# A change to a kernel

A Trainium2 kernel in Tile for eight cores. Each change is traced through the code before it is run; then its result is given, and at the end why.

## The inputs

From the reference program:

~~~python
kernel_name = 'mk_seq_postln_d1_jaxref_r4_67778f'
~~~

The reference program's inputs, by name, type and shape, before any split over the cores:

~~~text
L0_attn_x: bfloat16 [8, 512, 256]
L0_attn_Wqkv: bfloat16 [256, 768]
L0_attn_Wo: bfloat16 [256, 256]
L0_attn_bo: bfloat16 [256]
L0_ffn_ln1_w: bfloat16 [256]
L0_ffn_ln1_b: bfloat16 [256]
L0_ffn_w_qkv: bfloat16 [256, 768]
L0_ffn_w_proj: bfloat16 [256, 256]
L0_ffn_ln2_w: bfloat16 [256]
L0_ffn_ln2_b: bfloat16 [256]
L0_ffn_gate_w: bfloat16 [256, 8]
L0_ffn_gate_b: bfloat16 [8]
L0_ffn_w1: bfloat16 [8, 256, 1024]
L0_ffn_w2: bfloat16 [8, 1024, 256]
~~~

## The kernel

This version passes the check below.

~~~python
import math
import numpy as np
import concourse.bass as bass
from concourse import mybir
from concourse.kernels.custom_comms.mesh import tile_mesh_allgather_device
A = mybir.ActivationFunctionType
ALU = mybir.AluOpType
AX = mybir.AxisListType
BF = mybir.dt.bfloat16
FP = mybir.dt.float16
F32 = mybir.dt.float32
I32 = mybir.dt.int32
U16 = mybir.dt.uint16
T, D, H, HD, E, HID = 512, 256, 16, 16, 8, 1024
NT = T // 128
PAD = 8192
CORES = ("core_a", "core_b", "hbm")
def input_shard_spec():
    return {"L0_attn_x": (CORES, None, None)}
def _tables():
    half = HD // 2
    inv = 1.0 / 10000.0 ** (np.arange(half, dtype=np.float32) / np.float32(half))
    ang = np.arange(T, dtype=np.float32)[None, :] * inv[:, None]
    c, s = np.cos(ang), np.sin(ang)
    ct = np.concatenate([c, c], 0)
    st = np.concatenate([-s, s], 0)
    return np.tile(ct, (8, 1)).astype(np.float32), np.tile(st, (8, 1)).astype(np.float32)
def kernel(tc, ins, outs):
    nc = tc.nc
    ct_np, st_np = _tables()
    p = np.arange(128)
    blk = (p[:, None] // 16 == p[None, :] // 16).astype(np.float32)
    tri = (p[:, None] < p[None, :]).astype(np.float32)
    eye = np.eye(128, dtype=np.float32)
    mask = np.stack([(p // 16) % 2 == 0, (p // 16) % 2 == 1], 1).astype(np.float32)
    cst = np.concatenate([ct_np, st_np], 1)
    rope_d = nc.inline_tensor(cst.astype(mybir.dt.np(BF)), name="rope_d")
    mats_d = nc.inline_tensor(np.concatenate([eye, blk, tri], 1).astype(mybir.dt.np(BF)), name="mats_d")
    eyef_d = nc.inline_tensor(np.concatenate([eye, mask, p[:, None], p[:, None] // 16 == np.arange(8)[None, :], np.tile(2.0 * np.arange(8) * T / 2 + PAD / 2 - 1, (128, 1)), (p[:, None] % 16 == p[None, :] % 16) * 2.0], 1).astype(np.float32), name="eyef_d")
    iot = np.arange(T, dtype=np.float32)
    iota_d = nc.inline_tensor(np.tile(iot, (128, 1)).astype(np.float16), name="iota_d")
    eyeh_d = nc.inline_tensor(eye.astype(np.float16), name="eyeh_d")
    with tc.sbuf_pool(name="w", bufs=1) as wp, tc.sbuf_pool(name="a", bufs=1) as ap, tc.sbuf_pool(name="r", bufs=3) as rp:
        x = wp.tile([128, NT, D], BF, name="x")
        nc.sync.dma_start(out=x[:], in_=ins["L0_attn_x"][0].rearrange("(t p) d -> p t d", p=128))
        mats = wp.tile([128, 3, 128], BF, name="mats")
        nc.scalar.dma_start(out=mats[:], in_=mats_d[:].rearrange("p (a b) -> p a b", a=3))
        identb, blkones, trib = mats[:, 0, :], mats[:, 1, :], mats[:, 2, :]
        wqkv = wp.tile([128, 2, 3 * D], BF, name="wqkv")
        nc.sync.dma_start(out=wqkv[:], in_=ins["L0_attn_Wqkv"][:, :].rearrange("(k p) n -> p k n", p=128))
        rope = wp.tile([128, 2, T], BF, name="rope")
        nc.scalar.dma_start(out=rope[:], in_=rope_d[:].rearrange("p (a b) -> p a b", a=2))
        eyef = wp.tile([128, 147 + 128], F32, name="eyef")
        nc.scalar.dma_start(out=eyef[:], in_=eyef_d[:])
        identf = eyef[:, 0:128]
        eoff = eyef[:, 139:147]
        lmod = eyef[:, 147:275]
        eyeh = wp.tile([128, 128], FP, name="eyeh")
        nc.scalar.dma_start(out=eyeh[:], in_=eyeh_d[:])
        wo = wp.tile([128, 2, D], BF, name="wo")
        nc.sync.dma_start(out=wo[:], in_=ins["L0_attn_Wo"][:, :].rearrange("(k p) n -> p k n", p=128))
        bo = wp.tile([1, D], BF, name="bo")
        nc.sync.dma_start(out=bo[:], in_=ins["L0_attn_bo"][:].rearrange("(o n) -> o n", o=1))
        wqkv2 = wp.tile([128, 2, 3 * D], BF, name="wqkv2")
        nc.sync.dma_start(out=wqkv2[:], in_=ins["L0_ffn_w_qkv"][:, :].rearrange("(k p) n -> p k n", p=128))
        wpj = wp.tile([128, 2, D], BF, name="wpj")
        nc.sync.dma_start(out=wpj[:], in_=ins["L0_ffn_w_proj"][:, :].rearrange("(k p) n -> p k n", p=128))
        lnb = wp.tile([128, 4, 2], BF, name="lnb")
        for i, n in enumerate(("ln1_w", "ln1_b", "ln2_w", "ln2_b")):
            nc.gpsimd.dma_start(out=lnb[:, i, :], in_=ins["L0_ffn_" + n][:].rearrange("(k p) -> p k", p=128), allow_slow_non_contiguous=True) if False else None
        lnrow = wp.tile([8, 128], BF, name="lnrow")
        for i, n in enumerate(("ln1_w", "ln1_b", "ln2_w", "ln2_b")):
            nc.sync.dma_start(out=lnrow[2 * i:2 * i + 2, :], in_=ins["L0_ffn_" + n][:].rearrange("(k p) -> k p", p=128))
        gw = wp.tile([128, 2, E], BF, name="gw")
        nc.sync.dma_start(out=gw[:], in_=ins["L0_ffn_gate_w"][:, :].rearrange("(k p) n -> p k n", p=128))
        gb = wp.tile([1, E], BF, name="gb")
        nc.sync.dma_start(out=gb[:], in_=ins["L0_ffn_gate_b"][:].rearrange("(o n) -> o n", o=1))
        iota = wp.tile([128, T], FP, name="iota")
        nc.sync.dma_start(out=iota[:], in_=iota_d[:])
        w1 = wp.tile([128, E, 2, HID], BF, name="w1")
        w2 = wp.tile([128, E, 8, D], BF, name="w2")
        for e in range(E):
            nc.sync.dma_start(out=w1[:, e], in_=ins["L0_ffn_w1"][e].rearrange("(k p) h -> p k h", p=128))
            nc.sync.dma_start(out=w2[:, e], in_=ins["L0_ffn_w2"][e].rearrange("(k p) h -> p k h", p=128))
        nc.scalar.preload_act_table_set("natural_log_exp_and_others")
        onesr = wp.tile([1, 128], BF, name="onesr")
        nc.vector.memset(onesr[:], 1.0)
        onesb = wp.tile([128, 128], BF, name="onesb")
        nc.vector.memset(onesb[:], 1.0)
        onesh = wp.tile([128, 128], FP, name="onesh")
        nc.vector.memset(onesh[:], 1.0)
        onesf = wp.tile([1, 128], F32, name="onesf")
        nc.vector.memset(onesf[:], 1.0)
        EPS = 1e-5
        eps = wp.tile([128, 3], F32, name="eps")
        nc.vector.memset(eps[:, 0:1], 1e-6)
        nc.vector.memset(eps[:, 1:2], EPS)
        nc.vector.memset(eps[:, 2:3], EPS * EPS)
        vaug1 = wp.tile([128, NT, H, 17], BF, name="vaug1")
        nc.gpsimd.memset(vaug1[:], 1.0)
        vaug2 = wp.tile([128, NT, H, 17], FP, name="vaug2")
        nc.gpsimd.memset(vaug2[:], 1.0)
        wsw = wp.tile([128, 2, 32, 2, 8], BF, name="wsw")
        wv4 = wqkv[:, :, 0:512].rearrange("p k (h c i) -> p k h c i", c=2, i=8)
        for k in range(2):
            nc.vector.tensor_copy(wsw[:, k, :, 0, :], wv4[:, k, :, 1, :])
            nc.vector.tensor_copy(wsw[:, k, :, 1, :], wv4[:, k, :, 0, :])
        wsw2 = wsw[:].rearrange("p k h c i -> p k (h c i)")
        rsum = ap.tile([128, 2, NT, H], F32, name="rsum")
        def attention(psp, pmp, KT, QT, V, O, ai):
            for m in range(2):
                for par in range(2):
                    P = []
                    for kt in range(NT):
                        P.append(atp.tile([128, 4, T], BF, tag="P", name="P", bufs=8))
                        for u in range(2):
                            s = psp.tile([128, 2, T], F32, tag="s", name="s")
                            for j in range(2):
                                g = 2 * u + j
                                r = slice(32 * g, 32 * g + 32)
                                nc.tensor.matmul(s[:, j, :], KT[m][r, kt * 128:(kt + 1) * 128], QT[m][par][r, :], start=True, stop=True)
                            nc.scalar.activation(P[kt][:, 2 * u:2 * u + 2, :], s[:], A.Exp, scale=0.25)
                    av = pmp.tile([128, NT, 4, 17], F32, tag="m", name="av")
                    for t in range(NT):
                        for g in range(4):
                            h = m * 8 + 2 * g + par
                            for kt in range(NT):
                                nc.tensor.matmul(av[:, t, g, :], P[kt][:, g, t * 128:(t + 1) * 128], V[:, kt, h, :], start=(kt == 0), stop=(kt == NT - 1))
                    den = rsum[:, ai].rearrange("p t (m g c) -> p t m g c", m=2, c=2)[:, :, m, :, par]
                    nc.vector.tensor_copy(den, av[:, :, :, 16])
                    rec = rp.tile([128, NT, 4], F32, tag="rec", name="rec")
                    nc.vector.reciprocal(rec[:], den)
                    Ov = O[:].rearrange("p t (m g c i) -> p t m g c i", m=2, c=2, i=16)
                    for t in range(NT):
                        nc.vector.tensor_tensor(Ov[:, t, m, :, par, :], av[:, t, :, 0:16], rec[:, t, :].unsqueeze(2).to_broadcast([128, 4, 16]), ALU.mult)
        def ln_rs(mv, scale, eps_ap, name):
            l = rp.tile([128, 1], F32, tag="lnl", name="lnl")
            nc.scalar.activation(l[:], mv[:, 1:2], A.Ln, bias=eps_ap, scale=scale)
            r = rp.tile([128, 1], F32, tag=name, name=name)
            nc.scalar.activation(r[:], l[:], A.Exp, scale=-0.5)
            return r
        def stats(src):
            st = rp.tile([128, 6], F32, tag="st", name="st")
            nc.vector.bn_stats(st[:], src)
            mv = rp.tile([128, 2], F32, tag="mv", name="mv")
            nc.vector.bn_aggr(mv[:], st[:])
            return mv
        def norm(out, src, mv, r):
            nc.vector.tensor_scalar(out, src, mv[:, 0:1], r[:], ALU.subtract, ALU.mult)
        at_cm = tc.sbuf_pool(name="at", bufs=1)
        atp = at_cm.__enter__()
        x1 = atp.tile([128, NT, D], F32, name="x1")
        x2 = ap.tile([128, NT, D], F32, name="x2")
        x3 = ap.tile([128, NT, D], F32, name="x3")
        z2 = ap.tile([128, NT, D], F32, name="z2")
        z2h = ap.tile([128, NT, D], BF, name="z2h")
        lnc = ap.tile([128, 8], F32, name="lnc")
        hT = atp.tile([128, 2, T], FP, name="hT")
        with tc.psum_pool(name="ps", bufs=3) as psp, tc.psum_pool(name="pm", bufs=2) as pmp:
            def misc(shape, dt=F32):
                return pmp.tile(shape, dt, tag="m", name="m")
            xT = atp.tile([128, 2, T], BF, name="xT")
            for k in range(2):
                m_ = misc([128, NT, 128], BF)
                for t in range(NT):
                    nc.tensor.transpose(m_[:, t, :], x[:, t, k * 128:(k + 1) * 128], identb)
                nc.vector.tensor_copy(xT[:, k, :], m_[:].rearrange("p a b -> p (a b)"))
            m_ = misc([128, 8], BF)
            nc.tensor.transpose(m_[:], lnrow[:], mats[0:8, 0, 0:8])
            nc.vector.tensor_copy(lnc[:], m_[:])
            KT, QT = [], []
            for m in range(2):
                for s_ in range(2):
                    off = (1 - s_) * 256 + m * 128
                    ps = psp.tile([128, 2, T], F32, tag="s", name="s")
                    for k in range(2):
                        nc.tensor.matmul(ps[:, 0, :], wqkv[:, k, off:off + 128], xT[:, k, :], start=(k == 0), stop=(k == 1))
                    for k in range(2):
                        nc.tensor.matmul(ps[:, 1, :], wsw2[:, k, off:off + 128], xT[:, k, :], start=(k == 0), stop=(k == 1))
                    tt = rp.tile([128, 2, T], BF, tag="tt", name="tt")
                    nc.vector.tensor_tensor(tt[:], ps[:], rope[:], ALU.mult)
                    q = rp.tile([128, T], BF, tag="q", name="q")
                    nc.vector.tensor_tensor(q[:], tt[:, 0, :], tt[:, 1, :], ALU.add)
                    sq = rp.tile([128, T], BF, tag="sq", name="sq")
                    nc.vector.tensor_tensor(sq[:], q[:], q[:], ALU.mult)
                    ms = misc([128, T])
                    nc.tensor.matmul(ms[:], blkones, sq[:], start=True, stop=True)
                    l = rp.tile([128, T], F32, tag="l", name="l")
                    nc.scalar.activation(l[:], ms[:], A.Ln, bias=eps[:, 0:1])
                    rr = rp.tile([128, T], BF, tag="rr", name="rr")
                    nc.scalar.activation(rr[:], l[:], A.Exp, scale=-0.5)
                    if s_ == 0:
                        kt_ = atp.tile([128, T], BF, name=f"k1_{m}")
                        nc.vector.tensor_tensor(kt_[:], q[:], rr[:], ALU.mult)
                        KT.append(kt_)
                    else:
                        qq = []
                        for par in range(2):
                            q_ = atp.tile([128, T], BF, name=f"q1_{m}{par}")
                            nc.vector.scalar_tensor_tensor(q_[:], q[:], eyef[:, 128 + par:129 + par], rr[:], ALU.mult, ALU.mult)
                            qq.append(q_)
                        QT.append(qq)
                if m == 0:
                    for t in range(NT):
                        mv_ = misc([128, D])
                        for k in range(2):
                            nc.tensor.matmul(mv_[:], xT[:, k, t * 128:(t + 1) * 128], wqkv[:, k, 512:768], start=(k == 0), stop=(k == 1))
                        nc.vector.tensor_copy(vaug1[:, t, :, 0:16], mv_[:].rearrange("p (h i) -> p h i", h=H))
            O1 = atp.tile([128, NT, D], BF, name="O1")
            attention(psp, pmp, KT, QT, vaug1, O1, 0)
            for t in range(NT):
                mo = misc([128, 2, 128], BF)
                for k in range(2):
                    nc.tensor.transpose(mo[:, k, :], O1[:, t, k * 128:(k + 1) * 128], identb)
                oT = rp.tile([128, 2, 128], BF, tag="oT", name="oT")
                nc.vector.tensor_copy(oT[:], mo[:])
                u = misc([128, D])
                for k in range(2):
                    nc.tensor.matmul(u[:], oT[:, k, :], wo[:, k, :], start=(k == 0), stop=False)
                nc.tensor.matmul(u[:], identb, x[:, t, :], start=False, stop=False)
                nc.tensor.matmul(u[:], onesr[:], bo[:], start=False, stop=True)
                mv = stats(u[:])
                r1 = ln_rs(mv, 1.0, eps[:, 1:2], "r1")
                r2 = ln_rs(mv, 1.0 + EPS, eps[:, 2:3], "r2")
                norm(x1[:, t, :], u[:], mv, r1)
                z = rp.tile([128, D], FP, tag="z", name="z")
                norm(z[:], u[:], mv, r2)
                mz = misc([128, 2, 128], FP)
                for k in range(2):
                    nc.tensor.transpose(mz[:, k, :], z[:, k * 128:(k + 1) * 128], eyeh[:])
                for k in range(2):
                    nc.vector.tensor_scalar(hT[:, k, t * 128:(t + 1) * 128], mz[:, k, :], lnc[:, k:k + 1], lnc[:, 2 + k:3 + k], ALU.mult, ALU.add)
                mv_ = misc([128, D])
                for k in range(2):
                    nc.tensor.matmul(mv_[:], hT[:, k, t * 128:(t + 1) * 128], wqkv2[:, k, 512:768], start=(k == 0), stop=(k == 1))
                nc.vector.tensor_copy(vaug2[:, t, :, 0:16], mv_[:].rearrange("p (h i) -> p h i", h=H))
            KT, QT = [], []
            for m in range(2):
                ps = psp.tile([128, 2, T], F32, tag="s", name="s")
                for s_ in range(2):
                    off = (1 - s_) * 256 + m * 128
                    for k in range(2):
                        nc.tensor.matmul(ps[:, s_, :], wqkv2[:, k, off:off + 128], hT[:, k, :], start=(k == 0), stop=(k == 1))
                kt_ = atp.tile([128, T], FP, name=f"k2_{m}")
                nc.vector.tensor_copy(kt_[:], ps[:, 0, :])
                KT.append(kt_)
                qq = []
                for par in range(2):
                    q_ = atp.tile([128, T], FP, name=f"q2_{m}{par}")
                    nc.vector.tensor_scalar(q_[:], ps[:, 1, :], eyef[:, 128 + par:129 + par], None, ALU.mult)
                    qq.append(q_)
                QT.append(qq)
            O2 = atp.tile([128, NT, D], FP, name="O2")
            attention(psp, pmp, KT, QT, vaug2, O2, 1)
            gwf = ap.tile([128, 2, E], F32, name="gwf")
            nc.vector.tensor_copy(gwf[:], gw[:])
            gbf = ap.tile([1, E], F32, name="gbf")
            nc.vector.tensor_copy(gbf[:], gb[:])
            lg = ap.tile([128, NT, E], F32, name="lg")
            for t in range(NT):
                mo = misc([128, 2, 128], FP)
                for k in range(2):
                    nc.tensor.transpose(mo[:, k, :], O2[:, t, k * 128:(k + 1) * 128], eyeh[:])
                oT = rp.tile([128, 2, 128], FP, tag="oT2", name="oT2")
                nc.vector.tensor_copy(oT[:], mo[:])
                u = misc([128, D])
                for k in range(2):
                    nc.tensor.matmul(u[:], oT[:, k, :], wpj[:, k, :], start=(k == 0), stop=(k == 1))
                nc.vector.tensor_tensor(x2[:, t, :], u[:], x1[:, t, :], ALU.add)
                nc.gpsimd.tensor_tensor(x3[:, t, :], x2[:, t, :], x1[:, t, :], ALU.add)
                mv = stats(x2[:, t, :])
                r1 = ln_rs(mv, 1.0, eps[:, 1:2], "r1")
                norm(z2[:, t, :], x2[:, t, :], mv, r1)
                nc.gpsimd.tensor_copy(z2h[:, t, :], z2[:, t, :])
                mz = misc([128, 2, 128], F32)
                for k in range(2):
                    nc.tensor.transpose(mz[:, k, :], z2[:, t, k * 128:(k + 1) * 128], identf)
                xf = rp.tile([128, 2, 128], F32, tag="xf", name="xf")
                for k in range(2):
                    nc.vector.tensor_scalar(xf[:, k, :], mz[:, k, :], lnc[:, 4 + k:5 + k], lnc[:, 6 + k:7 + k], ALU.mult, ALU.add)
                ml = misc([128, E])
                for k in range(2):
                    nc.tensor.matmul(ml[:], xf[:, k, :], gwf[:, k, :], start=(k == 0), stop=False)
                nc.tensor.matmul(ml[:], onesf[:], gbf[:], start=False, stop=True)
                nc.vector.tensor_copy(lg[:, t, :], ml[:])
            at_cm.__exit__(None, None, None)
            mo_cm = tc.sbuf_pool(name="mo", bufs=1)
            mop = mo_cm.__enter__()
            iotf = mop.tile([128, 32], F32, name="iotf")
            nc.vector.tensor_copy(iotf[:], iota[:, 0:32])
            mx = mop.tile([128, NT], F32, name="mx")
            nc.vector.tensor_reduce(mx[:], lg[:], AX.X, ALU.max)
            oh = mop.tile([128, NT, E], F32, name="oh")
            nc.vector.tensor_tensor(oh[:], lg[:], mx[:].unsqueeze(2).to_broadcast([128, NT, E]), ALU.is_ge)
            rev = mop.tile([128, E], F32, name="rev")
            nc.vector.tensor_scalar(rev[:], iotf[:, 0:E], -1.0, float(E), ALU.mult, ALU.add)
            revb = rev[:].unsqueeze(1).to_broadcast([128, NT, E])
            nc.vector.tensor_tensor(oh[:], oh[:], revb, ALU.mult)
            nc.vector.tensor_reduce(mx[:], oh[:], AX.X, ALU.max)
            ohb = mop.tile([128, NT, E], BF, name="ohb")
            nc.vector.tensor_tensor(ohb[:], revb, mx[:].unsqueeze(2).to_broadcast([128, NT, E]), ALU.is_equal)
            mc = misc([128, NT + 1, E])
            for t in range(NT):
                for t2 in range(t):
                    nc.tensor.matmul(mc[:, t, :], onesb[:], ohb[:, t2, :], start=(t2 == 0), stop=False)
                nc.tensor.matmul(mc[:, t, :], trib, ohb[:, t, :], start=(t == 0), stop=True)
            for t in range(NT):
                nc.tensor.matmul(mc[:, NT, :], onesb[:], ohb[:, t, :], start=(t == 0), stop=(t == NT - 1))
            posE = mop.tile([128, NT, E], F32, name="posE")
            nc.vector.scalar_tensor_tensor(posE[:], mc[:, 0:NT, :], 1.0, ohb[:], ALU.add, ALU.mult)
            cnt = mop.tile([1, E], I32, name="cnt")
            nc.vector.tensor_scalar(cnt[:], mc[0:1, NT, :], 1.0, None, ALU.max)
            sl8 = mop.tile([128, NT, E], F32, name="sl8")
            nc.vector.scalar_tensor_tensor(sl8[:], posE[:], 0.0, eoff.unsqueeze(1).to_broadcast([128, NT, E]), ALU.add, ALU.add)
            nc.vector.tensor_tensor(sl8[:], sl8[:], ohb[:], ALU.mult)
            slot = mop.tile([128, NT], F32, name="slot")
            nc.vector.tensor_reduce(slot[:], sl8[:], AX.X, ALU.add)
            sR = mop.tile([128, NT, 8], F32, name="sR")
            nc.vector.tensor_tensor(sR[:], slot[:].unsqueeze(2).to_broadcast([128, NT, 8]), eyef[:, 131:139].unsqueeze(1).to_broadcast([128, NT, 8]), ALU.mult)
            nc.vector.tensor_scalar(posE[:], posE[:], -1.0, None, ALU.add)
            mi = misc([128, NT * 8])
            nc.tensor.matmul(mi[:], lmod, sR[:].rearrange("p a b -> p (a b)"), start=True, stop=True)
            gi = mop.tile([128, 2, 17], U16, name="gi")
            nc.vector.memset(gi[:], PAD)
            for hf in range(2):
                nc.vector.tensor_copy(gi[:, hf, 0:16], mi[:, hf * 16:(hf + 1) * 16])
        yall = mop.tile([128, PAD + E * T * 2], BF, name="yall")
        nc.gpsimd.memset(yall[:], 0.0)
        ob = mop.tile([128, NT, D], BF, name="ob")
        srP, srA, srV, srI, srO = [], [], [], [], []
        for e in range(E):
            v = nc.tensor.value_load(cnt[0:1, e:e + 1], min_val=1, max_val=T)
            r = nc.tensor.shape_register(e)
            nc.tensor.move_shape([r], [[(1, v)]])
            srP.append(r)
            v = nc.scalar.value_load(cnt[0:1, e:e + 1], min_val=1, max_val=T)
            r = nc.scalar.shape_register(e)
            nc.scalar.move_shape([r], [[(1, v), (T, 2)]])
            srA.append(r)
            v = nc.vector.value_load(cnt[0:1, e:e + 1], min_val=1, max_val=T)
            r3 = [nc.vector.shape_register(8 * i + e) for i in range(3)]
            nc.vector.move_shape(r3, [[(1, v)], [(1, v), (T, 2)], [(2, v), (1, 2)]])
            srV.append(r3[0])
            srI.append(r3[1])
            srO.append(r3[2])
        with tc.psum_pool(name="p2", bufs=1) as pp, tc.sbuf_pool(name="er", bufs=2) as er:
            for e in range(E):
                Pe = er.tile([128, NT, T], BF, tag="Pe", name="Pe")
                for t in range(NT):
                    nc.vector.tensor_scalar(Pe[:, t, :].shape_from_register(srV[e]), iota[:].shape_from_register(srV[e]), posE[:, t, e:e + 1], None, ALU.is_equal)
                xs = er.tile([128, 2, T], BF, tag="xs", name="xs")
                for k in range(2):
                    xp = pp.tile([128, T], F32, tag="xp", name="xp", bufs=2)
                    for t in range(NT):
                        nc.tensor.matmul(xp[:].shape_from_register(srP[e]), z2h[:, t, k * 128:(k + 1) * 128], Pe[:, t, :].shape_from_register(srP[e]), start=(t == 0), stop=(t == NT - 1))
                    nc.vector.tensor_scalar(xs[:, k, :].shape_from_register(srV[e]), xp[:].shape_from_register(srV[e]), lnc[:, 4 + k:5 + k], lnc[:, 6 + k:7 + k], ALU.mult, ALU.add)
                hb = er.tile([128, 8, T], BF, tag="hb", name="hb")
                for mp in range(4):
                    hp = pp.tile([128, 2, T], F32, tag="hp", name="hp", bufs=2)
                    for mi_ in range(2):
                        mt = 2 * mp + mi_
                        for k in range(2):
                            nc.tensor.matmul(hp[:, mi_, :].shape_from_register(srP[e]), w1[:, e, k, mt * 128:(mt + 1) * 128], xs[:, k, :].shape_from_register(srP[e]), start=(k == 0), stop=(k == 1))
                    nc.scalar.activation(hb[:, 2 * mp:2 * mp + 2, :].shape_from_register(srA[e]), hp[:].shape_from_register(srA[e]), A.Gelu_apprx_tanh)
                yp = pp.tile([128, 2, T], F32, tag="yp", name="yp")
                for dt_ in range(2):
                    for kh in range(8):
                        nc.tensor.matmul(yp[:, dt_, :].shape_from_register(srP[e]), w2[:, e, kh, dt_ * 128:(dt_ + 1) * 128], hb[:, kh, :].shape_from_register(srP[e]), start=(kh == 0), stop=(kh == 7))
                yo = yall[:, PAD + e * 2 * T:PAD + (e + 1) * 2 * T].rearrange("p (s d) -> p d s", d=2)
                nc.vector.tensor_copy(yo.shape_from_register(srO[e]), yp[:].shape_from_register(srI[e]))
        with tc.psum_pool(name="p3", bufs=2) as pp:
            for hf in range(2):
                gt = mop.tile([128, 258, 2], BF, name=f"gt{hf}")
                nc.gpsimd.indirect_copy(gt[:], yall[:].rearrange("p (s d) -> p s d", d=2), gi[:, hf, :], True)
                for tt in range(2):
                    t = hf * 2 + tt
                    c = pp.tile([128, 2, 128], BF, tag="c", name="c")
                    for dt_ in range(2):
                        nc.tensor.transpose(c[:, dt_, :], gt[:, tt * 128:(tt + 1) * 128, dt_], identb)
                    u = rp.tile([128, D], F32, tag="uf", name="uf")
                    nc.vector.tensor_tensor(u[:], c[:].rearrange("p a b -> p (a b)"), x3[:, t, :], ALU.add)
                    mv = stats(u[:])
                    r1 = ln_rs(mv, 1.0, eps[:, 1:2], "r1")
                    norm(ob[:, t, :], u[:], mv, r1)
        ev_cm = tc.sbuf_pool(name="ev", bufs=1)
        evp = ev_cm.__enter__()
        every = evp.tile([128, 8, NT * D], BF, name="every")
        tile_mesh_allgather_device(tc, every[:], ob[:].rearrange("p t d -> p (t d)"), "R p f -> S p R f", replica_groups=[list(range(8))])
        for r in range(8):
            nc.sync.dma_start(out=outs[0][r].rearrange("(t p) d -> p t d", p=128), in_=every[:, r, :].rearrange("p (t d) -> p t d", t=NT))
        ev_cm.__exit__(None, None, None)
        mo_cm.__exit__(None, None, None)
~~~

## The check

Each version is built for the chip and then run in the instruction-level simulator with its race detector on. The run must end, and the outputs must be finite and agree with the reference within bounds. A version can fail by a data race, a semaphore race, a deadlock, NaN or inf, wrong values, a read of memory that it has not written, or a refusal by the build. The simulator fills memory that was never written with NaN and refuses most reads of bytes that still belong to an earlier tile. Tile gives a tile its slot at its first write; tiles of one tag take their slots in the order in which the code first writes them, while other ready work may be reordered; a deadlock over slots is found when the kernel is built. The race detector takes semaphore waits and drains, with what follows from them, as order. Queue order serves between TensorE's matmuls and transposes, except in the row-tile case below; on another engine it does not order a compute instruction's write after an earlier compute instruction's read, whatever the distance. It also counts as data races, when nothing orders them, two engines on one PSUM bank and 32-partition quadrant, reads included; two matmuls from different row tiles of one tiling mode into one bank and quadrant; and two Pool instructions in which different Q7 cores both read or both write the same 16 partitions, the cores being counted from each operand's start partition. A wait on an engine's compute instruction covers its earlier compute instructions. Most reads of SBUF or PSUM bytes last written under another tensor's name are refused, padding included.

## Change 1, to the kernel above

~~~diff
--- before.py
+++ after.py
@@ -10,10 +10,8 @@
 FP = mybir.dt.float16
 F32 = mybir.dt.float32
 I32 = mybir.dt.int32
-U16 = mybir.dt.uint16
 T, D, H, HD, E, HID = 512, 256, 16, 16, 8, 1024
 NT = T // 128
-PAD = 8192
 CORES = ("core_a", "core_b", "hbm")
 def input_shard_spec():
     return {"L0_attn_x": (CORES, None, None)}
@@ -36,7 +34,7 @@
     cst = np.concatenate([ct_np, st_np], 1)
     rope_d = nc.inline_tensor(cst.astype(mybir.dt.np(BF)), name="rope_d")
     mats_d = nc.inline_tensor(np.concatenate([eye, blk, tri], 1).astype(mybir.dt.np(BF)), name="mats_d")
-    eyef_d = nc.inline_tensor(np.concatenate([eye, mask, p[:, None], p[:, None] // 16 == np.arange(8)[None, :], np.tile(2.0 * np.arange(8) * T / 2 + PAD / 2 - 1, (128, 1)), (p[:, None] % 16 == p[None, :] % 16) * 2.0], 1).astype(np.float32), name="eyef_d")
+    eyef_d = nc.inline_tensor(np.concatenate([eye, mask, np.zeros((128, 1)), p[:, None] + 128.0 * np.arange(4)[None, :]], 1).astype(np.float32), name="eyef_d")
     iot = np.arange(T, dtype=np.float32)
     iota_d = nc.inline_tensor(np.tile(iot, (128, 1)).astype(np.float16), name="iota_d")
     eyeh_d = nc.inline_tensor(eye.astype(np.float16), name="eyeh_d")
@@ -50,11 +48,9 @@
         nc.sync.dma_start(out=wqkv[:], in_=ins["L0_attn_Wqkv"][:, :].rearrange("(k p) n -> p k n", p=128))
         rope = wp.tile([128, 2, T], BF, name="rope")
         nc.scalar.dma_start(out=rope[:], in_=rope_d[:].rearrange("p (a b) -> p a b", a=2))
-        eyef = wp.tile([128, 147 + 128], F32, name="eyef")
+        eyef = wp.tile([128, 135], F32, name="eyef")
         nc.scalar.dma_start(out=eyef[:], in_=eyef_d[:])
         identf = eyef[:, 0:128]
-        eoff = eyef[:, 139:147]
-        lmod = eyef[:, 147:275]
         eyeh = wp.tile([128, 128], FP, name="eyeh")
         nc.scalar.dma_start(out=eyeh[:], in_=eyeh_d[:])
         wo = wp.tile([128, 2, D], BF, name="wo")
@@ -106,47 +102,45 @@
             nc.vector.tensor_copy(wsw[:, k, :, 0, :], wv4[:, k, :, 1, :])
             nc.vector.tensor_copy(wsw[:, k, :, 1, :], wv4[:, k, :, 0, :])
         wsw2 = wsw[:].rearrange("p k h c i -> p k (h c i)")
+        mhalf = wp.tile([128, 4], F32, name="mhalf")
+        nc.vector.memset(mhalf[:], -0.5)
         rsum = ap.tile([128, 2, NT, H], F32, name="rsum")
-        def attention(psp, pmp, KT, QT, V, O, ai):
-            for m in range(2):
-                for par in range(2):
-                    P = []
+        def scores(KT, QT, m, par, qh, kp):
+            ss = [psp.tile([128, 2, 2, 256], F32, tag="s", name="s") for _ in range(2)]
+            for kk in range(2):
+                for g in range(4):
+                    r = slice(32 * g, 32 * g + 32)
+                    kt = 2 * kp + kk
+                    nc.tensor.matmul(ss[g // 2][:, g % 2, kk, :], KT[m][r, kt * 128:(kt + 1) * 128], QT[m][par][r, qh * 256:(qh + 1) * 256], start=True, stop=True)
+            out = []
+            for u in range(2):
+                P = atp.tile([128, 2, 2, 256], BF, tag="P", name="P", bufs=20)
+                nc.scalar.activation(P[:], ss[u][:], A.Exp, scale=0.25)
+                out.append(P)
+            return out
+        def values(Ps, V, O, ai, m, par, qh):
+            av = pmp.tile([128, 2, 4, 17], F32, tag="av", name="av", bufs=1)
+            for tt in range(2):
+                for g in range(4):
+                    h = m * 8 + 2 * g + par
                     for kt in range(NT):
-                        P.append(atp.tile([128, 4, T], BF, tag="P", name="P", bufs=8))
-                        for u in range(2):
-                            s = psp.tile([128, 2, T], F32, tag="s", name="s")
-                            for j in range(2):
-                                g = 2 * u + j
-                                r = slice(32 * g, 32 * g + 32)
-                                nc.tensor.matmul(s[:, j, :], KT[m][r, kt * 128:(kt + 1) * 128], QT[m][par][r, :], start=True, stop=True)
-                            nc.scalar.activation(P[kt][:, 2 * u:2 * u + 2, :], s[:], A.Exp, scale=0.25)
-                    av = pmp.tile([128, NT, 4, 17], F32, tag="m", name="av")
-                    for t in range(NT):
-                        for g in range(4):
-                            h = m * 8 + 2 * g + par
-                            for kt in range(NT):
-                                nc.tensor.matmul(av[:, t, g, :], P[kt][:, g, t * 128:(t + 1) * 128], V[:, kt, h, :], start=(kt == 0), stop=(kt == NT - 1))
-                    den = rsum[:, ai].rearrange("p t (m g c) -> p t m g c", m=2, c=2)[:, :, m, :, par]
-                    nc.vector.tensor_copy(den, av[:, :, :, 16])
-                    rec = rp.tile([128, NT, 4], F32, tag="rec", name="rec")
-                    nc.vector.reciprocal(rec[:], den)
-                    Ov = O[:].rearrange("p t (m g c i) -> p t m g c i", m=2, c=2, i=16)
-                    for t in range(NT):
-                        nc.vector.tensor_tensor(Ov[:, t, m, :, par, :], av[:, t, :, 0:16], rec[:, t, :].unsqueeze(2).to_broadcast([128, 4, 16]), ALU.mult)
-        def ln_rs(mv, scale, eps_ap, name):
-            l = rp.tile([128, 1], F32, tag="lnl", name="lnl")
-            nc.scalar.activation(l[:], mv[:, 1:2], A.Ln, bias=eps_ap, scale=scale)
-            r = rp.tile([128, 1], F32, tag=name, name=name)
-            nc.scalar.activation(r[:], l[:], A.Exp, scale=-0.5)
-            return r
-        def stats(src):
+                        nc.tensor.matmul(av[:, tt, g, :], Ps[kt // 2][g // 2][:, g % 2, kt % 2, tt * 128:(tt + 1) * 128], V[:, kt, h, :], start=(kt == 0), stop=(kt == NT - 1))
+            den = rsum[:, ai].rearrange("p t (m c g) -> p t m c g", m=2, c=2)[:, 2 * qh:2 * qh + 2, m, par, :]
+            nc.vector.tensor_copy(den, av[:, :, :, 16])
+            rec = rp.tile([128, 2, 4], F32, tag="rec", name="rec")
+            nc.vector.reciprocal(rec[:], den)
+            Ov = O[:].rearrange("p t (m g c i) -> p t m g c i", m=2, c=2, i=16)
+            for tt in range(2):
+                nc.vector.tensor_tensor(Ov[:, 2 * qh + tt, m, :, par, :], av[:, tt, :, 0:16], rec[:, tt, :].unsqueeze(2).to_broadcast([128, 4, 16]), ALU.mult)
+        QUADS = [(m, par) for m in range(2) for par in range(2)]
+        def rsqrt(outp, inp):
+            nc.gpsimd.tensor_tensor(outp, inp, mhalf[:, 0:inp.shape[1]], ALU.pow)
+        def stats(mv, src):
             st = rp.tile([128, 6], F32, tag="st", name="st")
             nc.vector.bn_stats(st[:], src)
-            mv = rp.tile([128, 2], F32, tag="mv", name="mv")
-            nc.vector.bn_aggr(mv[:], st[:])
-            return mv
+            nc.vector.bn_aggr(mv, st[:])
         def norm(out, src, mv, r):
-            nc.vector.tensor_scalar(out, src, mv[:, 0:1], r[:], ALU.subtract, ALU.mult)
+            nc.vector.tensor_scalar(out, src, mv, r, ALU.subtract, ALU.mult)
         at_cm = tc.sbuf_pool(name="at", bufs=1)
         atp = at_cm.__enter__()
         x1 = atp.tile([128, NT, D], F32, name="x1")
@@ -156,9 +150,9 @@
         z2h = ap.tile([128, NT, D], BF, name="z2h")
         lnc = ap.tile([128, 8], F32, name="lnc")
         hT = atp.tile([128, 2, T], FP, name="hT")
-        with tc.psum_pool(name="ps", bufs=3) as psp, tc.psum_pool(name="pm", bufs=2) as pmp:
+        with tc.psum_pool(name="ps", bufs=3) as psp, tc.psum_pool(name="pm", bufs=1) as pmp:
             def misc(shape, dt=F32):
-                return pmp.tile(shape, dt, tag="m", name="m")
+                return pmp.tile(shape, dt, tag="m", name="m", bufs=1)
             xT = atp.tile([128, 2, T], BF, name="xT")
             for k in range(2):
                 m_ = misc([128, NT, 128], BF)
@@ -207,82 +201,119 @@
                             nc.tensor.matmul(mv_[:], xT[:, k, t * 128:(t + 1) * 128], wqkv[:, k, 512:768], start=(k == 0), stop=(k == 1))
                         nc.vector.tensor_copy(vaug1[:, t, :, 0:16], mv_[:].rearrange("p (h i) -> p h i", h=H))
             O1 = atp.tile([128, NT, D], BF, name="O1")
-            attention(psp, pmp, KT, QT, vaug1, O1, 0)
-            for t in range(NT):
-                mo = misc([128, 2, 128], BF)
+            O2 = atp.tile([128, NT, D], FP, name="O2")
+            KT2, QT2 = [], []
+            for m in range(2):
+                KT2.append(atp.tile([128, T], FP, name=f"k2_{m}"))
+                QT2.append([atp.tile([128, T], FP, name=f"q2_{m}{par}") for par in range(2)])
+            gwf = ap.tile([128, 2, E], F32, name="gwf")
+            nc.gpsimd.tensor_copy(gwf[:], gw[:])
+            gbf = ap.tile([1, E], F32, name="gbf")
+            nc.gpsimd.tensor_copy(gbf[:], gb[:])
+            lg = ap.tile([128, NT, E], F32, name="lg")
+            def post1(qh):
+                t0 = 2 * qh
+                mo = misc([128, 2, 2, 128], BF)
+                for tt in range(2):
+                    for k in range(2):
+                        nc.tensor.transpose(mo[:, k, tt, :], O1[:, t0 + tt, k * 128:(k + 1) * 128], identb)
+                oT = rp.tile([128, 2, 2, 128], BF, tag="oT", name="oT")
+                nc.vector.tensor_copy(oT[:], mo[:])
+                u = misc([128, 2, D])
+                for tt in range(2):
+                    nc.tensor.matmul(u[:, tt, :], identb, x[:, t0 + tt, :], start=True, stop=False)
+                    nc.tensor.matmul(u[:, tt, :], onesr[:], bo[:], start=False, stop=False)
+                    for k in range(2):
+                        nc.tensor.matmul(u[:, tt, :], oT[:, k, tt, :], wo[:, k, :], start=False, stop=(k == 1))
+                mv = rp.tile([128, 2, 2], F32, tag="mv", name="mv")
+                for tt in range(2):
+                    stats(mv[:, tt, :], u[:, tt, :])
+                vv = rp.tile([128, 4], F32, tag="vv", name="vv")
+                nc.gpsimd.tensor_scalar(vv[:, 0:2], mv[:, :, 1], 1.0 + EPS, EPS * EPS, ALU.mult, ALU.add)
+                nc.gpsimd.tensor_scalar(vv[:, 2:4], mv[:, :, 1], EPS, None, ALU.add)
+                rs = rp.tile([128, 4], F32, tag="rs", name="rs")
+                rsqrt(rs[:], vv[:])
+                z = rp.tile([128, 2, D], FP, tag="z", name="z")
+                for tt in range(2):
+                    norm(z[:, tt, :], u[:, tt, :], mv[:, tt, 0:1], rs[:, tt:tt + 1])
+                for tt in range(2):
+                    norm(x1[:, t0 + tt, :], u[:, tt, :], mv[:, tt, 0:1], rs[:, 2 + tt:3 + tt])
+                mz = misc([128, 2, 2, 128], FP)
+                for tt in range(2):
+                    for k in range(2):
+                        nc.tensor.transpose(mz[:, k, tt, :], z[:, tt, k * 128:(k + 1) * 128], eyeh[:])
+                c = slice(qh * 256, (qh + 1) * 256)
                 for k in range(2):
-                    nc.tensor.transpose(mo[:, k, :], O1[:, t, k * 128:(k + 1) * 128], identb)
-                oT = rp.tile([128, 2, 128], BF, tag="oT", name="oT")
+                    nc.vector.tensor_scalar(hT[:, k, c], mz[:, k].rearrange("p a b -> p (a b)"), lnc[:, k:k + 1], lnc[:, 2 + k:3 + k], ALU.mult, ALU.add)
+                ps = psp.tile([128, 2, 2, 256], F32, tag="s", name="s")
+                for m in range(2):
+                    for s_ in range(2):
+                        off = (1 - s_) * 256 + m * 128
+                        for k in range(2):
+                            nc.tensor.matmul(ps[:, m, s_, :], wqkv2[:, k, off:off + 128], hT[:, k, c], start=(k == 0), stop=(k == 1))
+                for m in range(2):
+                    nc.vector.tensor_copy(KT2[m][:, c], ps[:, m, 0, :])
+                    for par in range(2):
+                        nc.vector.tensor_scalar(QT2[m][par][:, c], ps[:, m, 1, :], eyef[:, 128 + par:129 + par], None, ALU.mult)
+                mv_ = misc([128, 2, D])
+                for tt in range(2):
+                    t = t0 + tt
+                    for k in range(2):
+                        nc.tensor.matmul(mv_[:, tt, :], hT[:, k, t * 128:(t + 1) * 128], wqkv2[:, k, 512:768], start=(k == 0), stop=(k == 1))
+                for tt in range(2):
+                    nc.vector.tensor_copy(vaug2[:, t0 + tt, :, 0:16], mv_[:, tt, :].rearrange("p (h i) -> p h i", h=H))
+            def post2(qh):
+                t0 = 2 * qh
+                mo = misc([128, 2, 2, 128], FP)
+                for tt in range(2):
+                    for k in range(2):
+                        nc.tensor.transpose(mo[:, k, tt, :], O2[:, t0 + tt, k * 128:(k + 1) * 128], eyeh[:])
+                oT = rp.tile([128, 2, 2, 128], FP, tag="oT2", name="oT2")
                 nc.vector.tensor_copy(oT[:], mo[:])
-                u = misc([128, D])
+                u = misc([128, 2, D])
+                for tt in range(2):
+                    for k in range(2):
+                        nc.tensor.matmul(u[:, tt, :], oT[:, k, tt, :], wpj[:, k, :], start=(k == 0), stop=(k == 1))
+                nc.vector.tensor_tensor(x2[:, t0:t0 + 2, :], u[:], x1[:, t0:t0 + 2, :], ALU.add)
+                nc.gpsimd.tensor_tensor(x3[:, t0:t0 + 2, :], x2[:, t0:t0 + 2, :], x1[:, t0:t0 + 2, :], ALU.add)
+                mv = rp.tile([128, 2, 2], F32, tag="mv", name="mv")
+                for tt in range(2):
+                    stats(mv[:, tt, :], x2[:, t0 + tt, :])
+                vv = rp.tile([128, 4], F32, tag="vv", name="vv")
+                nc.gpsimd.tensor_scalar(vv[:, 0:2], mv[:, :, 1], EPS, None, ALU.add)
+                rs = rp.tile([128, 4], F32, tag="rs", name="rs")
+                rsqrt(rs[:, 0:2], vv[:, 0:2])
+                for tt in range(2):
+                    norm(z2[:, t0 + tt, :], x2[:, t0 + tt, :], mv[:, tt, 0:1], rs[:, tt:tt + 1])
+                nc.gpsimd.tensor_copy(z2h[:, t0:t0 + 2, :], z2[:, t0:t0 + 2, :])
+                xf = rp.tile([128, 2, 2, 128], F32, tag="xf", name="xf", bufs=2)
+                mz = misc([128, 2, 2, 128], F32)
+                for tt in range(2):
+                    for k in range(2):
+                        nc.tensor.transpose(mz[:, k, tt, :], z2[:, t0 + tt, k * 128:(k + 1) * 128], identf)
                 for k in range(2):
-                    nc.tensor.matmul(u[:], oT[:, k, :], wo[:, k, :], start=(k == 0), stop=False)
-                nc.tensor.matmul(u[:], identb, x[:, t, :], start=False, stop=False)
-                nc.tensor.matmul(u[:], onesr[:], bo[:], start=False, stop=True)
-                mv = stats(u[:])
-                r1 = ln_rs(mv, 1.0, eps[:, 1:2], "r1")
-                r2 = ln_rs(mv, 1.0 + EPS, eps[:, 2:3], "r2")
-                norm(x1[:, t, :], u[:], mv, r1)
-                z = rp.tile([128, D], FP, tag="z", name="z")
-                norm(z[:], u[:], mv, r2)
-                mz = misc([128, 2, 128], FP)
-                for k in range(2):
-                    nc.tensor.transpose(mz[:, k, :], z[:, k * 128:(k + 1) * 128], eyeh[:])
-                for k in range(2):
-                    nc.vector.tensor_scalar(hT[:, k, t * 128:(t + 1) * 128], mz[:, k, :], lnc[:, k:k + 1], lnc[:, 2 + k:3 + k], ALU.mult, ALU.add)
-                mv_ = misc([128, D])
-                for k in range(2):
-                    nc.tensor.matmul(mv_[:], hT[:, k, t * 128:(t + 1) * 128], wqkv2[:, k, 512:768], start=(k == 0), stop=(k == 1))
-                nc.vector.tensor_copy(vaug2[:, t, :, 0:16], mv_[:].rearrange("p (h i) -> p h i", h=H))
-            KT, QT = [], []
-            for m in range(2):
-                ps = psp.tile([128, 2, T], F32, tag="s", name="s")
-                for s_ in range(2):
-                    off = (1 - s_) * 256 + m * 128
-                    for k in range(2):
-                        nc.tensor.matmul(ps[:, s_, :], wqkv2[:, k, off:off + 128], hT[:, k, :], start=(k == 0), stop=(k == 1))
-                kt_ = atp.tile([128, T], FP, name=f"k2_{m}")
-                nc.vector.tensor_copy(kt_[:], ps[:, 0, :])
-                KT.append(kt_)
-                qq = []
-                for par in range(2):
-                    q_ = atp.tile([128, T], FP, name=f"q2_{m}{par}")
-                    nc.vector.tensor_scalar(q_[:], ps[:, 1, :], eyef[:, 128 + par:129 + par], None, ALU.mult)
-                    qq.append(q_)
-                QT.append(qq)
-            O2 = atp.tile([128, NT, D], FP, name="O2")
-            attention(psp, pmp, KT, QT, vaug2, O2, 1)
-            gwf = ap.tile([128, 2, E], F32, name="gwf")
-            nc.vector.tensor_copy(gwf[:], gw[:])
-            gbf = ap.tile([1, E], F32, name="gbf")
-            nc.vector.tensor_copy(gbf[:], gb[:])
-            lg = ap.tile([128, NT, E], F32, name="lg")
-            for t in range(NT):
-                mo = misc([128, 2, 128], FP)
-                for k in range(2):
-                    nc.tensor.transpose(mo[:, k, :], O2[:, t, k * 128:(k + 1) * 128], eyeh[:])
-                oT = rp.tile([128, 2, 128], FP, tag="oT2", name="oT2")
-                nc.vector.tensor_copy(oT[:], mo[:])
-                u = misc([128, D])
-                for k in range(2):
-                    nc.tensor.matmul(u[:], oT[:, k, :], wpj[:, k, :], start=(k == 0), stop=(k == 1))
-                nc.vector.tensor_tensor(x2[:, t, :], u[:], x1[:, t, :], ALU.add)
-                nc.gpsimd.tensor_tensor(x3[:, t, :], x2[:, t, :], x1[:, t, :], ALU.add)
-                mv = stats(x2[:, t, :])
-                r1 = ln_rs(mv, 1.0, eps[:, 1:2], "r1")
-                norm(z2[:, t, :], x2[:, t, :], mv, r1)
-                nc.gpsimd.tensor_copy(z2h[:, t, :], z2[:, t, :])
-                mz = misc([128, 2, 128], F32)
-                for k in range(2):
-                    nc.tensor.transpose(mz[:, k, :], z2[:, t, k * 128:(k + 1) * 128], identf)
-                xf = rp.tile([128, 2, 128], F32, tag="xf", name="xf")
-                for k in range(2):
-                    nc.vector.tensor_scalar(xf[:, k, :], mz[:, k, :], lnc[:, 4 + k:5 + k], lnc[:, 6 + k:7 + k], ALU.mult, ALU.add)
-                ml = misc([128, E])
-                for k in range(2):
-                    nc.tensor.matmul(ml[:], xf[:, k, :], gwf[:, k, :], start=(k == 0), stop=False)
-                nc.tensor.matmul(ml[:], onesf[:], gbf[:], start=False, stop=True)
-                nc.vector.tensor_copy(lg[:, t, :], ml[:])
+                    nc.vector.tensor_scalar(xf[:, k], mz[:, k], lnc[:, 4 + k:5 + k], lnc[:, 6 + k:7 + k], ALU.mult, ALU.add)
+                ml = misc([128, 2, E])
+                for tt in range(2):
+                    for k in range(2):
+                        nc.tensor.matmul(ml[:, tt, :], xf[:, k, tt, :], gwf[:, k, :], start=(k == 0), stop=False)
+                    nc.tensor.matmul(ml[:, tt, :], onesf[:], gbf[:], start=False, stop=True)
+                nc.vector.tensor_copy(lg[:, t0:t0 + 2, :], ml[:])
+            for qh in range(2):
+                for m, par in QUADS:
+                    Ps = [scores(KT, QT, m, par, qh, kp) for kp in range(2)]
+                    values(Ps, vaug1, O1, 0, m, par, qh)
+                if qh == 0:
+                    post1(0)
+            P0 = [scores(KT2, QT2, m, par, 0, 0) for m, par in QUADS]
+            post1(1)
+            for i, (m, par) in enumerate(QUADS):
+                values([P0[i], scores(KT2, QT2, m, par, 0, 1)], vaug2, O2, 1, m, par, 0)
+            for i, (m, par) in enumerate(QUADS):
+                values([scores(KT2, QT2, m, par, 1, kp) for kp in range(2)], vaug2, O2, 1, m, par, 1)
+                if i == 0:
+                    post2(0)
+            post2(1)
             at_cm.__exit__(None, None, None)
             mo_cm = tc.sbuf_pool(name="mo", bufs=1)
             mop = mo_cm.__enter__()
@@ -310,24 +341,38 @@
             nc.vector.scalar_tensor_tensor(posE[:], mc[:, 0:NT, :], 1.0, ohb[:], ALU.add, ALU.mult)
             cnt = mop.tile([1, E], I32, name="cnt")
             nc.vector.tensor_scalar(cnt[:], mc[0:1, NT, :], 1.0, None, ALU.max)
+            one8 = mop.tile([128, E], F32, name="one8")
+            nc.vector.memset(one8[:], 1.0)
+            cntf = mop.tile([128, E], F32, name="cntf")
+            nc.vector.tensor_copy(cntf[:], mc[:, NT, :])
+            cum = mop.tile([128, E], F32, name="cum")
+            nc.vector.tensor_tensor_scan(cum[:], one8[:], cntf[:], 0.0, ALU.mult, ALU.add)
+            base = mop.tile([128, E], F32, name="base")
+            nc.vector.tensor_tensor(base[:], cum[:], cntf[:], ALU.subtract)
+            basei = mop.tile([1, E], I32, name="basei")
+            nc.vector.tensor_copy(basei[:], base[0:1, :])
+            bm1 = mop.tile([128, E], F32, name="bm1")
+            nc.vector.tensor_scalar(bm1[:], base[:], -1.0, None, ALU.add)
             sl8 = mop.tile([128, NT, E], F32, name="sl8")
-            nc.vector.scalar_tensor_tensor(sl8[:], posE[:], 0.0, eoff.unsqueeze(1).to_broadcast([128, NT, E]), ALU.add, ALU.add)
+            nc.vector.tensor_tensor(sl8[:], posE[:], bm1[:].unsqueeze(1).to_broadcast([128, NT, E]), ALU.add)
             nc.vector.tensor_tensor(sl8[:], sl8[:], ohb[:], ALU.mult)
             slot = mop.tile([128, NT], F32, name="slot")
             nc.vector.tensor_reduce(slot[:], sl8[:], AX.X, ALU.add)
-            sR = mop.tile([128, NT, 8], F32, name="sR")
-            nc.vector.tensor_tensor(sR[:], slot[:].unsqueeze(2).to_broadcast([128, NT, 8]), eyef[:, 131:139].unsqueeze(1).to_broadcast([128, NT, 8]), ALU.mult)
             nc.vector.tensor_scalar(posE[:], posE[:], -1.0, None, ALU.add)
-            mi = misc([128, NT * 8])
-            nc.tensor.matmul(mi[:], lmod, sR[:].rearrange("p a b -> p (a b)"), start=True, stop=True)
-            gi = mop.tile([128, 2, 17], U16, name="gi")
-            nc.vector.memset(gi[:], PAD)
-            for hf in range(2):
-                nc.vector.tensor_copy(gi[:, hf, 0:16], mi[:, hf * 16:(hf + 1) * 16])
-        yall = mop.tile([128, PAD + E * T * 2], BF, name="yall")
-        nc.gpsimd.memset(yall[:], 0.0)
+            dg = mop.tile([128, NT, 128], FP, name="dg")
+            for t in range(NT):
+                nc.vector.tensor_scalar(dg[:, t, :], eyeh[:], slot[:, t:t + 1], None, ALU.mult)
+            mb = misc([128, T])
+            nc.tensor.matmul(mb[:], onesh[:], dg[:].rearrange("p a b -> p (a b)"), start=True, stop=True)
+            slb = mop.tile([128, T], FP, name="slb")
+            nc.vector.tensor_copy(slb[:], mb[:])
+            PT = mop.tile([128, NT, T], BF, name="PT")
+            for j in range(NT):
+                nc.vector.tensor_scalar(PT[:, j, :], slb[:], eyef[:, 131 + j:132 + j], None, ALU.is_equal)
+        ys = mop.tile([128, 2, 2 * T], BF, name="ys")
+        nc.gpsimd.memset(ys[:], 0.0)
         ob = mop.tile([128, NT, D], BF, name="ob")
-        srP, srA, srV, srI, srO = [], [], [], [], []
+        srP, srA, srV, bases = [], [], [], []
         for e in range(E):
             v = nc.tensor.value_load(cnt[0:1, e:e + 1], min_val=1, max_val=T)
             r = nc.tensor.shape_register(e)
@@ -338,11 +383,10 @@
             nc.scalar.move_shape([r], [[(1, v), (T, 2)]])
             srA.append(r)
             v = nc.vector.value_load(cnt[0:1, e:e + 1], min_val=1, max_val=T)
-            r3 = [nc.vector.shape_register(8 * i + e) for i in range(3)]
-            nc.vector.move_shape(r3, [[(1, v)], [(1, v), (T, 2)], [(2, v), (1, 2)]])
-            srV.append(r3[0])
-            srI.append(r3[1])
-            srO.append(r3[2])
+            r = nc.vector.shape_register(e)
+            nc.vector.move_shape([r], [[(1, v)]])
+            srV.append(r)
+            bases.append(nc.vector.value_load(basei[0:1, e:e + 1], min_val=0, max_val=T))
         with tc.psum_pool(name="p2", bufs=1) as pp, tc.sbuf_pool(name="er", bufs=2) as er:
             for e in range(E):
                 Pe = er.tile([128, NT, T], BF, tag="Pe", name="Pe")
@@ -366,22 +410,31 @@
                 for dt_ in range(2):
                     for kh in range(8):
                         nc.tensor.matmul(yp[:, dt_, :].shape_from_register(srP[e]), w2[:, e, kh, dt_ * 128:(dt_ + 1) * 128], hb[:, kh, :].shape_from_register(srP[e]), start=(kh == 0), stop=(kh == 7))
-                yo = yall[:, PAD + e * 2 * T:PAD + (e + 1) * 2 * T].rearrange("p (s d) -> p d s", d=2)
-                nc.vector.tensor_copy(yo.shape_from_register(srO[e]), yp[:].shape_from_register(srI[e]))
+                nc.vector.tensor_copy(ys[:, :, bass.ds(bases[e], T)], yp[:])
         with tc.psum_pool(name="p3", bufs=2) as pp:
+            yy = mop.tile([128, NT, D], BF, name="yy")
+            for j in range(NT):
+                y = pp.tile([128, 2, 128], BF, tag="c", name="c")
+                for dt_ in range(2):
+                    nc.tensor.transpose(y[:, dt_, :], ys[:, dt_, j * 128:(j + 1) * 128], identb)
+                nc.vector.tensor_copy(yy[:, j, :], y[:].rearrange("p a b -> p (a b)"))
             for hf in range(2):
-                gt = mop.tile([128, 258, 2], BF, name=f"gt{hf}")
-                nc.gpsimd.indirect_copy(gt[:], yall[:].rearrange("p (s d) -> p s d", d=2), gi[:, hf, :], True)
+                c = pp.tile([128, 2, D], F32, tag="cc", name="cc")
                 for tt in range(2):
                     t = hf * 2 + tt
-                    c = pp.tile([128, 2, 128], BF, tag="c", name="c")
-                    for dt_ in range(2):
-                        nc.tensor.transpose(c[:, dt_, :], gt[:, tt * 128:(tt + 1) * 128, dt_], identb)
-                    u = rp.tile([128, D], F32, tag="uf", name="uf")
-                    nc.vector.tensor_tensor(u[:], c[:].rearrange("p a b -> p (a b)"), x3[:, t, :], ALU.add)
-                    mv = stats(u[:])
-                    r1 = ln_rs(mv, 1.0, eps[:, 1:2], "r1")
-                    norm(ob[:, t, :], u[:], mv, r1)
+                    for j in range(NT):
+                        nc.tensor.matmul(c[:, tt, :], PT[:, j, t * 128:(t + 1) * 128], yy[:, j, :], start=(j == 0), stop=(j == NT - 1))
+                u = rp.tile([128, 2, D], F32, tag="uf", name="uf", bufs=2)
+                nc.vector.tensor_tensor(u[:], c[:], x3[:, 2 * hf:2 * hf + 2, :], ALU.add)
+                mv = rp.tile([128, 2, 2], F32, tag="mv", name="mv")
+                for tt in range(2):
+                    stats(mv[:, tt, :], u[:, tt, :])
+                vv = rp.tile([128, 4], F32, tag="vv", name="vv")
+                nc.gpsimd.tensor_scalar(vv[:, 0:2], mv[:, :, 1], EPS, None, ALU.add)
+                rs = rp.tile([128, 4], F32, tag="rs", name="rs")
+                rsqrt(rs[:, 0:2], vv[:, 0:2])
+                for tt in range(2):
+                    norm(ob[:, 2 * hf + tt, :], u[:, tt, :], mv[:, tt, 0:1], rs[:, tt:tt + 1])
         ev_cm = tc.sbuf_pool(name="ev", bufs=1)
         evp = ev_cm.__enter__()
         every = evp.tile([128, 8, NT * D], BF, name="every")
~~~

### Trace

1. Hunks in order.
 - `U16`, `PAD` go. `eyef_d` becomes eye, mask, one zero column, four slot-number columns; tile `eyef` is 135 wide, and `eoff`, `lmod` go.
 - `mhalf` is added. `attention` becomes `scores` and `values`: tag `P` 20 slots, tag `s` per two heads, new PSUM tag `av`.
 - `ln_rs` becomes a Pool `pow`; `stats` and `norm` take slices.
 - Pool `pm` goes to one buffer; tag `m` has one slot.
 - `post1` and `post2` handle two token tiles at once, with a new interleaving of the two attentions.
 - Routing: `cntf`, `cum`, `base`, `basei`, `bm1`, `dg`, `slb`, `PT` replace `sR`, `gi`; `ys` replaces `yall`.
 - `bases` registers replace `srI`, `srO`. The expert output goes to `ys[:, :, bass.ds(bases[e], T)]` from `yp[:]`.
 - The combine becomes transposes into `yy`, then matmuls with `PT`.

2. `eyef` columns: 128 + 2 + 1 + 4 = 135. `eyef[:, 128 + par:129 + par]` reads the masks at 128 and 129; `eyef[:, 131 + j:132 + j]` reads 131 to 134, holding p + 128j. The constants agree with the tile width.

3. PSUM in the attention phase. A tile `[128, 2, 2, 256]` F32 is 4096 B, two banks; three of them take six. `m` and `av` take one each (`u` is 2·256·4 = 2048 B, `av` 544 B). Total 8 of 8, and it fits.

4. Does `scores` put two row tiles into one bank? Head g uses rows 32g to 32g+31 and writes `ss[g // 2][:, g % 2, kk, :]`. The index g % 2 picks a 2 KiB bank and kk a half of it. Trips: kk=0 g=0 gives ss[0] bank 0; g=1 ss[0] bank 1; g=3 ss[1] bank 1; kk=1 g=0 returns to ss[0] bank 0, still row tile 0. Within one `scores` call each bank sees one row tile. The second `start=True` clears bits, not data, as the Trainium skill's PSUM page states, and the kk=0 half was a finished one-matmul group. No conflict arises within the call.

5. Indices in `values`. `Ps[kt // 2][g // 2][:, g % 2, kt % 2, tt * 128:...]` matches the layout written above: kt=3, g=2 reads Ps[1], tile 1, head 0, kk=1. Queries come from half qh, so the output lands in `Ov[:, 2 * qh + tt, ...]`. `den` is [128, 2, 4], equal to `av[:, :, :, 16]`. The (tt, g) groups each close before the next start in the one bank.

6. Can the single `m` slot or tag `P` deadlock? In `post1`, `mo` ends at the `oT` copy, `u` at both `norm` pairs, which precede `mz` in the code, and `mz` ends at the `hT` writes before `mv_`. In `post2`, `u` ends at `x2`, `mz` at `xf`, then `ml`. In routing, `mc` is last read by `cntf`, before `mb`. For `P`, `P0` keeps 4·2 = 8 tiles while later `scores` add 2 or 4, well below 20. Tag `s` holds two live in `scores`, with three slots. Every tile's last reader precedes the write that needs its slot, so no cycle forms.

7. Are the early scores fed? `P0` uses kp=0 (keys 0 to 255) and qh=0, both written by `post1(0)`. Keys 256 to 511 and `vaug2` tiles 2 and 3 come from `post1(1)`, before the first second-layer `values`. They are fed.

8. Normalisation. `vv[:, 0:2]` is var·(1+EPS)+EPS² and `vv[:, 2:4]` var+EPS; `z` uses `rs[:, tt]`, `x1` uses `rs[:, 2 + tt]`. In `post2` only columns 0:2 are written and read. Pool operands are all SBUF and start at partition 0. Whether Pool takes `ALU.pow` in `tensor_tensor` the Trainium skill does not say; nothing printed refuses it.

9. SBUF at its peak, in bytes per partition. `w`: 89,024. `a`: 15,104. `r`: small tags 480, `tt` 6144, `q`/`sq`/`rr` 9216, `l` 6144, `oT`/`oT2`/`z` 9216, `xf` 4096, `uf` 4096, giving 39,392. `at`: x1 4096, hT, xT, O1, O2 8192, first K/Q 6144, second K/Q 6144, P 20·2048 = 40,960, giving 65,536. Total 209,056, against the roughly 208 KiB (212,992) of the SBUF page in the Trainium skill. It fits with about 3,800 to spare. The expert phase drops `at` and is smaller.

10. Routing arithmetic. `posE` is (pos+1)·onehot, `bm1` is base−1, so `slot` = base+pos, 0 to 511, exact in fp16. The scan 1·state + cnt gives the inclusive sum; subtracting `cntf` gives the start. The `onesh` matmul over `dg` puts every token's slot on all partitions, and `PT` compares with p+128j. The combine is a correct gather.

11. Destination bounds of the expert copy. `bases` is at most 512, so `ds(512, 512)` ends at 1024, the width of `ys`. A later expert overwrites an earlier one's tail, and only columns 0 to 511 are transposed. Values in the tail are therefore discarded. The destination is in bounds.

12. Source of the same copy: who writes `yp`'s 512 columns per half? The writers are `nc.tensor.matmul(yp[:, dt_, :].shape_from_register(srP[e]), ...)` with shape `[(1, v)]`, v = count of expert e. Only columns 0 to v−1 of each half are written. The before-code read `yp[:].shape_from_register(srI[e])`, v columns only; the new line is `nc.vector.tensor_copy(ys[:, :, bass.ds(bases[e], T)], yp[:])`, all 512.

13. First trip, e=0. With 512 tokens over 8 experts, v is about 64; columns 64 to 511 of both halves have no writer under `yp`. Pool `p2` takes xp 2 + hp 4 + yp 2 = 8 banks, so `yp` lies on banks used earlier by `s`, `m` or `av`, whose bytes carry those tiles' names, or on bytes never written. No memset of `yp` exists. Only an expert 0 holding all 512 tokens would fill the tile. Other register-shaped reads, `hp` through `srA` and `xp` through `srV`, stay at v columns.

14. Remaining places. `yy` transposes read `ys[:, dt_, 0:512]`, zeroed by Pool and then overwritten; `cc` groups close per tt; `u`, `mv`, `ob` follow the same shapes as step 8. These hold.

15. Weighing. Attention, slots, space and routing close. The over-wide read of `yp[:]` is met on every schedule at the first expert, before any value can reach the output; that the tail is later discarded does not stop the read. Forecast: the run is refused for reading PSUM bytes that this tile never wrote. A NaN report would be the secondary form.

Verdict before the run: it reads memory that it has not written, or goes out of bounds (chance of passing: 5 in 100).

### Result

The version read memory that it had not written, or went out of bounds.

~~~text
concourse.bass_interp.WorkerFailure: Worker process crashed during simulation: 1 (exit code 1), 2 (exit code 1), 3 (exit code 1), 4 (exit code 1), 5 (exit code 1), 6 (exit code 1), 7 (exit code 1), 8 (exit code 1)
Worker 1 raised RuntimeError: Attempt to read data for psum tensor yp_2100 (id: 122) accessed memory that's potentially conflicting with
- av_1505 (line 122, id: 109)
- m_1645 (line 155, id: 115)
~~~

## Trying a fix

Steps 12 and 13 found this: the refused read is of psum tensor yp_2100 (id 122), on bytes still held by av_1505 (line 122, id 109) and m_1645 (line 155, id 115). Every column needs a writer; a memset keeps the fixed-width copy into `ys`.

~~~diff
--- before.py
+++ after.py
@@ -408,4 +408,5 @@
                     nc.scalar.activation(hb[:, 2 * mp:2 * mp + 2, :].shape_from_register(srA[e]), hp[:].shape_from_register(srA[e]), A.Gelu_apprx_tanh)
                 yp = pp.tile([128, 2, T], F32, tag="yp", name="yp")
+                nc.vector.memset(yp[:], 0.0)
                 for dt_ in range(2):
                     for kh in range(8):
~~~

The memset gives all 1024 columns a writer under `yp`, and each half's `start=True` matmul then overwrites its first v columns. Tails become zeros, replaced by the next expert or discarded. The tile keeps its two banks, so `p2` stays at eight, and the memset waits for the previous expert's copy. The remaining risk is a fault in the combine, or a race around the register-addressed writes to `ys`, that the early stop hid. Chance of passing: 88 in 100.

The patched version passed the check.

The run confirms that every byte the fixed-width copy reads now has a writer under `yp`; the patched version was not run on a chip. What reaches the output is unchanged, so the patch only quiets the check. It adds a VectorE memset per expert and makes the first `yp` matmul wait for it. A copy whose source and destination are shaped to v columns again would avoid the surplus read; that version was not run.

## Why change 1 failed

The deciding rule is the check's: most reads of SBUF or PSUM bytes last written under another tensor's name are refused, this copy's among them. Before the change, `yp[:].shape_from_register(srI[e])` stopped the read at v. By the code only the checker objects (chip not run): the next expert's 512-wide copy starts no later than `bases[e]` plus v, and the last expert's surplus begins at column 512 or 513, beyond the transposes' reads.

The trace in hindsight. The forecast was right, and steps 12 and 13 decided it. One detail of step 12 is inexact: v is not simply the count of expert e, because `cnt` is clamped by `1.0, None, ALU.max`, so an empty expert has v = 1; the verdict does not turn on it. The byte total in step 9 recounts to 209,056 (89,024 + 15,104 + 39,392 + 65,536) once small tiles are padded to 32 bytes, leaving about 3,800; the `w` figure includes 32 bytes for `lnb`, which no executed line writes (its DMA stands behind `if False`). "v is about 64" in step 13 is an average, not a printed count; any v below 512 serves. Step 13 listed "`s`, `m` or `av`"; the message narrows this to `av` and `m`. Step 8's doubt about Pool taking `ALU.pow` is settled as far as the build and simulator go, since the patched version keeps that line and passes. Step 11 already showed that the tail is discarded.

To carry over. When a copy out of PSUM goes from a register-shaped length to the full tile, compare its extent with what the matmuls write: the read must stop where the writes stop, or the surplus columns need a writer under that tile's name, even if later overwrites discard them.
